# A change to a kernel

A Trainium2 kernel in raw Bass for eight cores. Each change is traced through the code before it is run; then its result is given, and at the end why.

## The inputs

The reference program's inputs, by name, type and shape, before any split over the cores:

~~~text
L0_attn_hidden_states: float32 [4, 2048, 2048]
L0_attn_Wq: float32 [2048, 2048]
L0_attn_bq: float32 [2048]
L0_attn_Wk: float32 [512, 2048]
L0_attn_bk: float32 [512]
L0_attn_Wv: float32 [512, 2048]
L0_attn_bv: float32 [512]
L0_attn_Wo: float32 [2048, 2048]
L0_ffn_down_w: float32 [2048, 1024]
L0_ffn_down_b: float32 [1024]
L0_ffn_up_w: float32 [1024, 2048]
L0_ffn_up_b: float32 [2048]
L0_ffn_router_w: float32 [2048, 8]
L0_ffn_router_b: float32 [8]
L0_ffn_shared_w1: float32 [1024, 1024]
L0_ffn_shared_b1: float32 [1024]
L0_ffn_shared_w2: float32 [1024, 1024]
L0_ffn_shared_b2: float32 [1024]
L0_ffn_core_w: float32 [2048, 2048]
L0_ffn_core_b: float32 [2048]
L0_ffn_e0_w1: float32 [1024, 1024]
L0_ffn_e0_b1: float32 [1024]
L0_ffn_e0_w2: float32 [1024, 1024]
L0_ffn_e0_b2: float32 [1024]
L0_ffn_e1_w1: float32 [1024, 2048]
L0_ffn_e1_b1: float32 [2048]
L0_ffn_e1_w2: float32 [2048, 1024]
L0_ffn_e1_b2: float32 [1024]
L0_ffn_e2_w1: float32 [1024, 3072]
L0_ffn_e2_b1: float32 [3072]
L0_ffn_e2_w2: float32 [3072, 1024]
L0_ffn_e2_b2: float32 [1024]
L0_ffn_e3_w1: float32 [1024, 4096]
L0_ffn_e3_b1: float32 [4096]
L0_ffn_e3_w2: float32 [4096, 1024]
L0_ffn_e3_b2: float32 [1024]
L0_ffn_e4_w1: float32 [1024, 1024]
L0_ffn_e4_b1: float32 [1024]
L0_ffn_e4_w2: float32 [1024, 1024]
L0_ffn_e4_b2: float32 [1024]
L0_ffn_e5_w1: float32 [1024, 2048]
L0_ffn_e5_b1: float32 [2048]
L0_ffn_e5_w2: float32 [2048, 1024]
L0_ffn_e5_b2: float32 [1024]
L0_ffn_e6_w1: float32 [1024, 3072]
L0_ffn_e6_b1: float32 [3072]
L0_ffn_e6_w2: float32 [3072, 1024]
L0_ffn_e6_b2: float32 [1024]
L0_ffn_e7_w1: float32 [1024, 4096]
L0_ffn_e7_b1: float32 [4096]
L0_ffn_e7_w2: float32 [4096, 1024]
L0_ffn_e7_b2: float32 [1024]
~~~

## The kernel

This version passes the check below.

~~~python
import numpy as np
import ml_dtypes
import concourse.bass as bass
import concourse.mybir as mybir
from concourse.bass_utils import run_bass_kernel_spmd
F32 = mybir.dt.float32
BF16 = mybir.dt.bfloat16
I32 = mybir.dt.int32
AF = mybir.ActivationFunctionType
ALU = mybir.AluOpType
AX = mybir.AxisListType
HID = 2048
T = 1024
L = 1024
NE = 8
HE = [1024, 2048, 3072, 4096, 1024, 2048, 3072, 4096]
NCH = [h // 128 for h in HE]
CH_BASE = np.cumsum([0] + NCH).tolist()
NCH_TOT = sum(NCH)
EPS_ATTN = 1e-6
EPS_LN = 1e-5
CAP = [448, 320, 256, 192, 448, 320, 256, 192]
STRIDE = 1032
GROUPS = [(e, g) for e in range(NE) for g in range(HE[e] // 1024)]
NG = len(GROUPS)
WQ0, WO0, DN0, SW1, CO0 = 2, 6, 10, 12, 13
EX0 = 17
SW2 = EX0 + 2 * NG
UP0 = SW2 + 1
NBLK = UP0 + 2
class Count:
    def __init__(self, handle):
        self.h = handle
        self.v = 0
class Lane:
    def __init__(self, count):
        self.count = count
        self.q = []
        self.seen = {}
    def after(self, *toks):
        for tok in toks:
            if tok is None:
                continue
            c, val = tok
            if self.seen.get(id(c), 0) >= val:
                continue
            self.seen[id(c)] = val
            self.q.append(lambda eng, h=c.h, val=val: eng.wait_ge(h, val))
    def do(self, fn, *toks):
        self.after(*toks)
        self.q.append(fn)
    def step(self, fn, *toks):
        self.after(*toks)
        c = self.count
        c.v += 1
        self.q.append(lambda eng, h=c.h: fn(eng).then_inc(h, 1))
        return (c, c.v)
    def dma(self, c, out, in_, *toks):
        self.after(*toks)
        c.v += 16
        self.q.append(lambda eng, h=c.h: eng.dma_start(out, in_).then_inc(h, 16))
        return (c, c.v)
    def branch(self, count):
        kept = (self.q, self.seen, self.count)
        self.q, self.seen, self.count = [], dict(self.seen), count
        return kept
    def join(self, kept, flag):
        body = self.q
        self.q, self.seen, self.count = kept
        def run_if(eng):
            reg = eng.value_load(flag)
            with eng.If(reg > 0):
                for it in body:
                    it(eng)
        self.q.append(run_if)
    def run(self, eng):
        for it in self.q:
            it(eng)
def build_nc():
    C = CAP
    nc = bass.Bass("TRN2", target_bir_lowering=False,
                   detect_race_conditions=False)
    def din(name, shape, dt=F32):
        return nc.dram_tensor(name, list(shape), dt, kind="ExternalInput")
    wts = din("wts", (NBLK, 4, 128, 2048))
    x4 = din("x4", (4, 4, 128, 2048))
    bq_t = din("bq_t", (128, 16))
    bk_b = din("bk_b", (128, 512))
    bv_b = din("bv_b", (128, 512))
    down_b_t = din("down_b_t", (128, 8))
    up_b_t = din("up_b_t", (128, 16))
    core_b_t = din("core_b_t", (128, 16))
    b1_t = din("b1_t", (128, NCH_TOT + 8))
    b2all = din("b2all", (9, L))
    rw32 = din("rw32", (128, 512))
    rb_b = din("rb_b", (128, 64))
    cst_f = din("cst_f", (128, 488))
    cst_h = din("cst_h", (128, 384), BF16)
    sel_h = din("sel_h", (48, 2048), BF16)
    out = nc.dram_tensor("out", [HID, T], F32, kind="ExternalOutput")
    xg = nc.dram_tensor("xg", [NE * STRIDE, L], BF16, kind="Internal")
    yd = nc.dram_tensor("yd", [NE * STRIDE, L], F32, kind="Internal")
    import contextlib
    stx = contextlib.ExitStack()
    def sb(name, shape, dt):
        return stx.enter_context(nc.sbuf_tensor(name, list(shape), dt))
    def cnt(name):
        return Count(stx.enter_context(nc.semaphore(name)))
    bank = [stx.enter_context(nc.psum_tensor(f"bk{i}", [128, 512], F32))
            for i in range(8)]
    bankh = [b.bitcast(BF16) for b in bank]
    rA = sb("rA", (128, 16384), F32)
    rB = sb("rB", (128, 8192), F32)
    rC = sb("rC", (128, 8192), F32)
    rD = sb("rD", (128, 4096), F32)
    rE = sb("rE", (128, 4096), F32)
    rS = sb("rS", (128, 4096), F32)
    ms = sb("ms", (128, 6144), F32)
    smx = sb("smx", (128, 528), F32)
    def hv(t):
        return t[:].bitcast(BF16)
    slot = {
        "A0": hv(rA)[:, 0:8192], "A1": hv(rA)[:, 8192:16384],
        "A2": hv(rA)[:, 16384:24576], "A3": hv(rA)[:, 24576:32768],
        "B0": hv(rB)[:, 0:8192], "B1": hv(rB)[:, 8192:16384],
        "C0": hv(rC)[:, 0:8192], "C1": hv(rC)[:, 8192:16384],
        "D": hv(rD), "E": hv(rE), "S": hv(rS),
    }
    cin = {k: [cnt(f"c{k}_{q}") for q in range(4)] for k in slot}
    bqs = sb("bqs", (128, 16), F32)
    dbs = sb("dbs", (128, 8), F32)
    ubs = sb("ubs", (128, 16), F32)
    cbs = sb("cbs", (128, 16), F32)
    bsum = sb("bsum", (128, 16), F32)
    b1s = sb("b1s", (128, NCH_TOT + 8), F32)
    rbb = sb("rbb", (128, 64), F32)
    cf = sb("cf", (128, 488), F32)
    ch = sb("ch", (128, 384), BF16)
    epsc = sb("epsc", (128, 1), F32)
    wc = sb("wc", (128, 256), BF16)
    gat = sb("gat", (128, 16), F32)
    slt = sb("slt", (128, 16), I32)
    flg = sb("flg", (128, 1), I32)
    matf = cf[:, 0:128]
    selr = cf[:, 128:136]
    w8c = cf[:, 136:200]
    nct = cf[:, 200:264]
    sbase = cf[:, 264:336]
    capc = cf[:, 336:344]
    wct = cf[:, 344:472]
    idb = ch[:, 0:128]
    trib = ch[:, 128:256]
    oneb = ch[:, 256:384]
    kvaug = hv(smx)[:, 0:520]
    ksel = hv(smx)[:, 520:776]
    rws = smx[:, 0:512]
    def msl(a, n=512):
        return ms[:, a:a + n]
    cPE, cAC, cDV, cPO = cnt("cPE"), cnt("cAC"), cnt("cDV"), cnt("cPO")
    c_ld = cnt("c_ld")
    c_zf = cnt("c_zf")
    c_sel = cnt("c_sel")
    c_rw = cnt("c_rw")
    c_xr = [cnt(f"c_xr{i}") for i in range(4)]
    c_sc = cnt("c_sc")
    c_lx = [cnt(f"c_lx{i}") for i in range(4)]
    c_ys = [cnt(f"c_ys{i}") for i in range(4)]
    c_ga = [cnt(f"c_ga{i}") for i in range(2)]
    c_rr = cnt("c_rr")
    c_out = cnt("c_out")
    pe, ac, dv, po, sp = Lane(cPE), Lane(cAC), Lane(cDV), Lane(cPO), Lane(None)
    def load(name, blk, *free):
        po.after(*free)
        return [po.dma(cin[name][q], slot[name][:, q * 2048:(q + 1) * 2048],
                       wts.ap()[blk, q]) for q in range(4)]
    bfree = [None] * 8
    def mm(o, lt, r, a, z, skip=False):
        return lambda e: e.matmul(o, lt, r, start=a, stop=z,
                                  skip_group_check=skip)
    def tp(o, i, idn):
        return lambda e: e.transpose(o, i, idn)
    def act(o, i, f, bias=None, scale=None):
        kw = {}
        if bias is not None:
            kw["bias"] = bias
        if scale is not None:
            kw["scale"] = scale
        return lambda e: e.activation(o, i, f, **kw)
    def tt(o, a, b, op):
        return lambda e: e.tensor_tensor(o, a, b, op)
    def ts(o, a, s1, s2, o1, o2=None):
        if o2 is None:
            return lambda e: e.tensor_scalar(o, a, s1, None, o1)
        return lambda e: e.tensor_scalar(o, a, s1, s2, o1, o2)
    def stt(o, a, s, b, o1, o2):
        return lambda e: e.scalar_tensor_tensor(o, a, s, b, o1, o2)
    def cp(o, i):
        return lambda e: e.tensor_copy(o, i)
    def mset(o, val):
        return lambda e: e.memset(o, val)
    wk, xb, wv = [], [[], [], [], []], []
    for q in range(4):
        cs = slice(q * 2048, (q + 1) * 2048)
        wk.append(po.dma(cin["D"][q], slot["D"][:, cs], wts.ap()[0, q]))
        xb[2].append(po.dma(cin["A2"][q], slot["A2"][:, cs], x4.ap()[2, q]))
        wv.append(po.dma(cin["E"][q], slot["E"][:, cs], wts.ap()[1, q]))
    for b in (3, 0, 1):
        for q in range(4):
            cs = slice(q * 2048, (q + 1) * 2048)
            xb[b].append(po.dma(cin[f"A{b}"][q], slot[f"A{b}"][:, cs],
                                x4.ap()[b, q]))
    bkb, bvb = msl(0), msl(512)
    for s_, d_ in [(bk_b, bkb), (bv_b, bvb), (bq_t, bqs[:]), (down_b_t, dbs[:]),
                   (up_b_t, ubs[:]), (core_b_t, cbs[:]), (b1_t, b1s[:]),
                   (rb_b, rbb[:]), (cst_f, cf[:]), (cst_h, ch[:])]:
        t_ld = sp.dma(c_ld, d_, s_.ap())
    sel = ms[0:48, 4096:5120].bitcast(BF16)
    t_sel = sp.dma(c_sel, sel, sel_h.ap())
    zy = rC[:, 0:1024]
    zt = hv(rC)[:, 0:1024]
    dv.do(mset(epsc[:, 0:1], EPS_LN))
    t_zm = dv.step(mset(zy, 0.0))
    for e in range(NE):
        for r0 in range(0, C[e], 128):
            t_zf = sp.dma(c_zf, xg.ap()[e * STRIDE + r0:e * STRIDE + r0 + 128, :],
                          zt, t_zm)
    skr = [hv(rB)[:, i * 512:(i + 1) * 512] for i in range(8)]
    vr = [hv(rB)[:, 4096 + i * 520:4096 + (i + 1) * 520] for i in range(8)]
    ones4d = hv(rB)[:, 4096:4096 + 8 * 520].rearrange(
        "p (s g c) -> p s g c", g=4, c=130)[:, :, :, 128:130]
    t_one = dv.step(mset(ones4d, 1.0))
    t1 = [msl(1024), msl(1536)]
    t2 = [msl(2048), msl(2560)]
    t3 = [msl(3072), msl(3584)]
    t_sk = [None] * 16
    t_kv = [None] * 16
    t3_tok = [None, None]
    t2_tok = [None, None]
    def kv_evict(s, kb, vb, tk, tv):
        i = s % 2
        ring_free = t_kv[s - 8] if s >= 8 else None
        dv.after(t_ld)
        a = dv.step(tt(t1[i], bank[kb][:], bkb, ALU.add), tk)
        bfree[kb] = a
        m = dv.step(ts(t2[i], t1[i], 0.0, None, ALU.min), a, t2_tok[i])
        x = ac.step(act(t3[i], t2[i], AF.Exp), m, t3_tok[i])
        t2_tok[i] = x
        vd = vr[s % 8].rearrange("p (g c) -> p g c", c=130)[:, :, 0:128]
        v = dv.step(tt(vd, bank[vb][:].rearrange("p (g c) -> p g c", c=128),
                       bvb.rearrange("p (g c) -> p g c", c=128), ALU.add),
                    tv, ring_free, t_one)
        bfree[vb] = v
        t_sk[s] = dv.step(stt(skr[s % 8], t1[i], 0.0, t3[i], ALU.max, ALU.add),
                          x)
        t3_tok[i] = t_sk[s]
    def kv_state(s):
        pe.after(t_sk[s])
        if s == 0:
            pe.after(bfree[6], bfree[7])
        for g in range(4):
            f = mm(bank[6 + g // 2][:, (g % 2) * 130:(g % 2) * 130 + 129],
                   skr[s % 8][:, g * 128:(g + 1) * 128],
                   vr[s % 8][:, g * 130:g * 130 + 129],
                   s == 0 and g % 2 == 0, s == 15, True)
            if g == 3:
                t_kv[s] = pe.step(f)
            else:
                pe.do(f)
    xs = lambda b, jc, s: slot[f"A{b}"][:, jc * 512 + s * 128:
                                        jc * 512 + s * 128 + 128]
    wkc = lambda jc: slot["D"][:, jc * 512:(jc + 1) * 512]
    wvc = lambda jc: slot["E"][:, jc * 512:(jc + 1) * 512]
    tks, tvs = [None] * 4, [None] * 4
    for q in range(4):
        for wsl, wt, b0, tt_ in ((wkc, wk, 0, tks), (wvc, wv, 4, tvs)):
            pe.after(wt[q], xb[2][q])
            for s in range(4):
                for jc in range(4 * q, 4 * q + 4):
                    f = mm(bank[b0 + s][:], xs(2, jc, s), wsl(jc),
                           jc == 0, jc == 15)
                    if jc == 15:
                        tt_[s] = pe.step(f)
                    else:
                        pe.do(f)
    t_x2done = tvs[3]
    for s in range(4):
        kv_evict(s, s, 4 + s, tks[s], tvs[s])
    kv_next = 0
    t_x3done = None
    for n, b in enumerate((3, 0, 1)):
        pe.after(*xb[b])
        for s4 in range(4):
            s = 4 + 4 * n + s4
            kb = 2 * (s % 3)
            toks = []
            for wsl, bi in ((wkc, kb), (wvc, kb + 1)):
                pe.after(bfree[bi])
                for jc in range(16):
                    f = mm(bank[bi][:], xs(b, jc, s4), wsl(jc), jc == 0, jc == 15)
                    if jc == 15:
                        toks.append(pe.step(f))
                    else:
                        pe.do(f)
            kv_evict(s, kb, kb + 1, toks[0], toks[1])
            while kv_next <= s - 3:
                kv_state(kv_next)
                kv_next += 1
            if s == 7:
                t_x3done = toks[1]
    t_kvw = toks[1]
    sp.after(t_x2done)
    for e in range(NE):
        for r0 in range(C[e], STRIDE, 128):
            m = min(128, STRIDE - r0)
            t_zf = sp.dma(c_zf, yd.ap()[e * STRIDE + r0:e * STRIDE + r0 + m, :],
                          zy[0:m, :])
    QS = ["S", "A2", "A3", "C1"]
    wq = [None] * 4
    wq[0] = load("S", WQ0)
    wq[3] = load("C1", WQ0 + 3)
    wq[1] = load("A2", WQ0 + 1, t_x2done)
    wq[2] = load("A3", WQ0 + 2, t_x3done)
    OS = ["D", "E", "S", "B0"]
    wo = [None] * 4
    wo[0] = load("D", WO0, t_kvw)
    wo[1] = load("E", WO0 + 1, t_kvw)
    sq = lambda th, h: slot[f"B{th}"][:, h * 512:(h + 1) * 512]
    at = lambda th, h: slot[f"C{th}"][:, h * 512:(h + 1) * 512]
    rdn = [ms[0:48, 5120:5376].bitcast(BF16), ms[0:48, 5376:5632].bitcast(BF16)]
    rcp = ms[0:16, 5632:6144]
    bcs = [msl(0), msl(512)]
    dv.do(mset(ms[0:48, 5120:5632], 0.0))
    t_sq = [[None] * 16, [None] * 16]
    t_rd = [None, None]
    t_bcs = [None, None]
    t_ksel = None
    def kv_finish():
        for g in range(4):
            c = dv.step(cp(kvaug[:, g * 130:g * 130 + 129],
                           bank[6 + g // 2][:, (g % 2) * 130:(g % 2) * 130 + 129]),
                        t_kv[15])
        z = dv.step(mset(ksel, 0.0))
        bfree[6] = bfree[7] = c
        dv.after(z, c)
        for h in range(16):
            g = h // 4
            k = dv.step(cp(ksel[:, 17 * h:17 * h + 1],
                           kvaug[:, g * 130 + 128:g * 130 + 129]))
        return k
    def den_mm(th, h):
        pe.after(t_sq[th][h], t_ksel)
        if h == 0:
            pe.after(bfree[6 + th])
        f = mm(bank[6 + th][0:16, :], ksel[:, h * 16:h * 16 + 16], sq(th, h),
               h == 0, h == 15)
        return pe.step(f)
    def rden(th, tok):
        a = dv.step(ts(rcp, bank[6 + th][0:16, :], EPS_ATTN, None, ALU.add), tok)
        bfree[6 + th] = a
        b = dv.step(lambda e: e.reciprocal(rcp, rcp), a)
        c = dv.step(cp(rdn[th][0:16, :], rcp), b)
        t_rd[th] = dv.step(tt(rdn[th][32:48, :], rcp, rdn[th][0:16, :],
                              ALU.subtract), c)
    def attn_head(th, h):
        b = pe.step(mm(bank[5][:], sel[:, h * 128:(h + 1) * 128], rdn[th],
                       True, True), t_rd[th], t_sel, bfree[5])
        n = pe.step(mm(bank[4][:], kvaug[:, (h // 4) * 130:(h // 4) * 130 + 128],
                       sq(th, h), True, True), bfree[4])
        c = ac.step(act(bcs[h % 2], bank[5][:], AF.Copy), b, t_bcs[h % 2])
        bfree[5] = c
        t = dv.step(tt(at(th, h), bank[4][:], bcs[h % 2], ALU.mult), n, c, t_zf,
                    q_last[3])
        bfree[4] = t_bcs[h % 2] = t
        return n, t
    t_at = [[None] * 16, [None] * 16]
    t1_tok = [None, None]
    q_last = [None] * 4
    nq = 0
    for th in range(2):
        for f_ in range(16):
            bi = nq % 3
            i = nq % 2
            blk = f_ // 4
            pe.after(bfree[bi], wq[blk][f_ % 4], *xb[th])
            for jc in range(16):
                f = mm(bank[bi][:],
                       slot[QS[blk]][:, (f_ % 4) * 2048 + jc * 128:
                                     (f_ % 4) * 2048 + jc * 128 + 128],
                       slot[f"A{th}"][:, jc * 512:(jc + 1) * 512],
                       jc == 0, jc == 15)
                if jc == 15:
                    tq = pe.step(f)
                else:
                    pe.do(f)
            if th == 1 and f_ % 4 == 3:
                q_last[blk] = tq
            if th == 0 and f_ == 0:
                while kv_next < 16:
                    kv_state(kv_next)
                    kv_next += 1
                t_ksel = kv_finish()
            r = ac.step(act(t1[i], bank[bi][:], AF.Relu, bias=bqs[:, f_:f_ + 1]),
                        tq, t1_tok[i], t3_tok[i])
            m = dv.step(ts(t2[i], bank[bi][:], bqs[:, f_:f_ + 1], 0.0, ALU.add,
                           ALU.min), r, t2_tok[i])
            bfree[bi] = m
            x = ac.step(act(t3[i], t2[i], AF.Exp), m, t3_tok[i])
            t2_tok[i] = x
            ring_free = t_kv[15]
            t_sq[th][f_] = dv.step(tt(sq(th, f_), t1[i], t3[i], ALU.add), x,
                                   ring_free)
            t1_tok[i] = t3_tok[i] = t_sq[th][f_]
            nq += 1
            if f_ >= 2:
                td = den_mm(th, f_ - 2)
            if th == 1 and f_ >= 1:
                t_at[0][f_ - 1] = attn_head(0, f_ - 1)
        if th == 0:
            pend = [14, 15]
            for h in pend:
                td = den_mm(0, h)
            rden(0, td)
    t_at[0][15] = attn_head(0, 15)
    for h in (14, 15):
        td = den_mm(1, h)
    rden(1, td)
    t_qdone = tq
    wo[2] = load("S", WO0 + 2, q_last[0])
    wo[3] = load("B0", WO0 + 3, t_at[0][15][0], t_kv[15])
    y1 = lambda th, oc: rA[:, th * 8192 + oc * 512:th * 8192 + oc * 512 + 512]
    x2b = lambda th, oc: slot[f"B{1 - th}"][:, oc * 512:(oc + 1) * 512]
    gx2 = lambda th, oc: slot[f"C{th}"][:, oc * 512:(oc + 1) * 512]
    xr = [[rA[:, 12288 + i * 512:12288 + (i + 1) * 512] for i in range(4)],
          [msl(1024 + i * 512) for i in range(4)]]
    S1 = [rA[:, 14336:14848], msl(4096)]
    S2 = [rA[:, 14848:15360], msl(4608)]
    sqt = [msl(3072), msl(3584)]
    mean, rstd = msl(0), msl(512)
    tmp = [msl(5120), msl(5632)]
    t_sqt = [t3_tok[0], t3_tok[1]]
    t_xr = [None] * 4
    t_stat = [None, None]
    t_x2 = [[None] * 16, [None] * 16]
    t_x2b = [[None] * 16, [None] * 16]
    t_gx2 = [[None] * 16, [None] * 16]
    t_tmp = [None, None]
    t_mr = None
    wo_done = [[None] * 4, [None] * 4]
    def ln_stats(s1, s2, toks, after_mean):
        a = pe.step(mm(bank[6][:], matf, s1, True, True), bfree[6], *toks)
        b = pe.step(mm(bank[7][:], matf, s2, True, True), bfree[7])
        c = dv.step(cp(mean, bank[6][:]), a, after_mean)
        d = dv.step(tt(rstd, mean, mean, ALU.mult), c)
        e = dv.step(tt(rstd, bank[7][:], rstd, ALU.subtract), b, d)
        bfree[6], bfree[7] = c, e
        f = ac.step(act(rstd, rstd, AF.Sqrt, bias=epsc[:, 0:1]), e)
        return dv.step(lambda en: en.reciprocal(rstd, rstd), f), b
    def ln1_tile(th, oc):
        i = oc % 2
        a = dv.step(tt(tmp[i], y1(th, oc), mean, ALU.subtract), t_stat[th],
                    t_tmp[i])
        b = dv.step(tt(y1(th, oc), tmp[i], rstd, ALU.mult), a)
        t_tmp[i] = b
        t_x2[th][oc] = b
        t_x2b[th][oc] = ac.step(act(x2b(th, oc), y1(th, oc), AF.Copy), b,
                                wo_done[1][3] if th == 1 else t_at[1][15][0])
        t_gx2[th][oc] = ac.step(act(gx2(th, oc), y1(th, oc), AF.Gelu),
                                wo_done[th][3])
    nw = 0
    ys2 = [None, None]
    for th in range(2):
        for oc in range(16):
            bi = nw % 3
            blk = oc // 4
            i = oc % 2
            rb = oc % 4
            xtok = sp.dma(c_xr[rb], xr[th][rb],
                          x4.ap()[th, oc // 4, :, (oc % 4) * 512:(oc % 4) * 512 + 512],
                          t_xr[rb], q_last[2] if th == 0 else None,
                          t1_tok[0], t1_tok[1], t2_tok[0], t2_tok[1])
            pe.after(bfree[bi], wo[blk][oc % 4])
            for fc in range(16):
                if oc == 0:
                    pe.after(t_at[th][fc][1])
                f = mm(bank[bi][:],
                       slot[OS[blk]][:, (oc % 4) * 2048 + fc * 128:
                                     (oc % 4) * 2048 + fc * 128 + 128],
                       at(th, fc), fc == 0, fc == 15)
                if fc == 15:
                    tw = pe.step(f)
                else:
                    pe.do(f)
            if oc % 4 == 3:
                wo_done[th][blk] = tw
            ty = dv.step(tt(y1(th, oc), bank[bi][:], xr[th][rb], ALU.add), tw, xtok)
            bfree[bi] = t_xr[rb] = ty
            tq2 = ac.step(act(sqt[i], y1(th, oc), AF.Square), ty, t_sqt[i])
            if oc == 0:
                q0 = tq2
            elif oc == 1:
                s1t = dv.step(tt(S1[th], y1(th, 0), y1(th, 1), ALU.add), ty)
                s2t = dv.step(tt(S2[th], sqt[0], sqt[1], ALU.add), q0, tq2)
                t_sqt = [s2t, s2t]
            else:
                s1t = dv.step(tt(S1[th], S1[th], y1(th, oc), ALU.add), ty, s1t)
                s2t = dv.step(tt(S2[th], S2[th], sqt[i], ALU.add), tq2, s2t)
                t_sqt[i] = s2t
            nw += 1
            if th == 0:
                t_at[1][oc] = attn_head(1, oc)
            elif oc == 0:
                t_stat[0], _ = ln_stats(S1[0], S2[0], ys2[0], t_at[1][15][1])
            else:
                ln1_tile(0, oc - 1)
        ys2[th] = (s1t, s2t)
    ln1_tile(0, 15)
    dn = [load("D", DN0, wo_done[1][0]), load("E", DN0 + 1, wo_done[1][1])]
    t_rw = sp.dma(c_rw, rws, rw32.ap(), t_at[1][15][0])
    lgt = [msl(1024), msl(1536)]
    t_lg = [None, None]
    t_lgm = [None] * 8
    def router(th):
        pe.after(bfree[5], t_rw)
        for jc in range(16):
            q = jc % 4
            f = mm(bank[5][32 * q:32 * q + 32, :], rws[:, jc * 32:(jc + 1) * 32],
                   y1(th, jc), jc < 4, jc >= 12)
            pe.after(t_x2[th][jc])
            tr = pe.step(f)
        t_lg[th] = dv.step(cp(lgt[th], bank[5][:]), tr)
        bfree[5] = t_lg[th]
    def logits(th):
        if th == 0:
            pe.after(bfree[4])
        for k in range(4):
            ti = 4 * th + k
            t_lgm[ti] = pe.step(mm(bank[4][:, ti * 8:(ti + 1) * 8],
                                   lgt[th][:, k * 128:(k + 1) * 128], selr,
                                   ti == 0, ti == 7, True), t_lg[th])
    gT = lambda th, lc: slot["S"][:, th * 4096 + lc * 512:
                                  th * 4096 + (lc + 1) * 512]
    t_gT = [[None] * 8, [None] * 8]
    dn_last = [None, None]
    nd = 0
    def down_tile(th, lc):
        nonlocal nd
        bi = nd % 3
        blk = lc // 4
        pe.after(bfree[bi], dn[blk][lc % 4])
        for jc in range(16):
            pe.after(t_x2b[th][jc])
            f = mm(bank[bi][:],
                   slot["DE"[blk]][:, (lc % 4) * 2048 + jc * 128:
                                   (lc % 4) * 2048 + jc * 128 + 128],
                   x2b(th, jc), jc == 0, jc == 15)
            if jc == 15:
                td = pe.step(f)
            else:
                pe.do(f)
        dn_last[blk] = td
        t_gT[th][lc] = ac.step(act(gT(th, lc), bank[bi][:], AF.Gelu,
                                   bias=dbs[:, lc:lc + 1]), td,
                               wo_done[1][2])
        bfree[bi] = t_gT[th][lc]
        nd += 1
        return td
    grow = lambda ti: hv(ms)[:, ti * 1024:(ti + 1) * 1024]
    t_gr = [None] * 8
    def grow_tile(ti):
        th, k = ti // 4, ti % 4
        bi = 6 + ti % 2
        pe.after(bfree[bi])
        for lc in range(8):
            t = pe.step(tp(bankh[bi][:, lc * 128:(lc + 1) * 128],
                           gT(th, lc)[:, k * 128:(k + 1) * 128], idb),
                        t_gT[th][lc])
        t_gr[ti] = dv.step(cp(grow(ti), bankh[bi][:]), t, t_lgm[7],
                           t_tmp[0], t_tmp[1])
        bfree[bi] = t_gr[ti]
    router(0)
    for lc in range(2):
        down_tile(0, lc)
    t_stat[1], _ = ln_stats(S1[1], S2[1], ys2[1], t_tmp[1])
    for oc in range(16):
        ln1_tile(1, oc)
    logits(0)
    for lc in range(2, 8):
        t_d0 = down_tile(0, lc)
    router(1)
    sw1 = load("B1", SW1, t_d0)
    down_tile(1, 4)
    logits(1)
    for lc in (5, 6, 7):
        down_tile(1, lc)
    co = [None] * 4
    co[0] = load("E", CO0, dn_last[1])
    def r3(a):
        return a.rearrange("p (t e) -> p t e", e=8)
    def rt(i):
        return ms[:, 5120 + i * 64:5184 + i * 64]
    def bc(a):
        return a.unsqueeze(2).to_broadcast((128, 8, 8))
    lg, e1, mk1, lg2, mk2, wk_, pr, Mf = [rt(i) for i in range(8)]
    sl = ms[:, 5632:5704]
    m1 = ms[:, 5704:5712]
    m2 = ms[:, 5712:5720]
    mx = ms[:, 5720:5728]
    sm = ms[:, 5728:5736]
    p1 = ms[:, 5736:5744]
    t_e = ms[:, 5744:5752]
    sf = ms[:, 5752:5768]
    ov = ms[:, 5768:5776]
    ovm = ms[:, 5776:5777]
    M9 = ms[:, 5780:5816].bitcast(BF16)
    cM = ms[:, 5816:5852].bitcast(BF16)
    cMf = ms[:, 5860:5932]
    def d1(fn, *toks):
        nonlocal t_r
        t_r = dv.step(fn, t_r, *toks)
        return t_r
    t_r = None
    def red(o, a, op):
        return lambda e: e.tensor_reduce(o, r3(a), AX.X, op)
    def routing():
        nonlocal t_r
        d1(tt(lg, bank[4][:, 0:64], rbb[:], ALU.add), t_lgm[7], t_tmp[0], t_tmp[1])
        bfree[4] = t_r
        d1(tt(lg, lg, nct, ALU.add))
        d1(red(m1, lg, ALU.max))
        d1(tt(r3(e1), r3(lg), bc(m1), ALU.is_ge))
        d1(tt(wk_, e1, w8c, ALU.mult))
        d1(red(mx, wk_, ALU.max))
        d1(tt(r3(mk1), r3(wk_), bc(mx), ALU.is_equal))
        d1(stt(lg2, mk1, -1e30, lg, ALU.mult, ALU.add))
        d1(red(m2, lg2, ALU.max))
        d1(tt(r3(e1), r3(lg2), bc(m2), ALU.is_ge))
        d1(tt(wk_, e1, w8c, ALU.mult))
        d1(red(mx, wk_, ALU.max))
        d1(tt(r3(mk2), r3(wk_), bc(mx), ALU.is_equal))
        d1(tt(r3(pr), r3(lg), bc(m1), ALU.subtract))
        x = ac.step(act(pr, pr, AF.Exp), t_r)
        a = dv.step(tt(t_e, m2, m1, ALU.subtract))
        x2 = ac.step(act(t_e, t_e, AF.Exp), a)
        d1(tt(Mf, mk1, mk2, ALU.add))
        d1(mset(cMf, 0.0))
        for t in range(1, 9):
            d1(tt(cMf[:, t * 8:t * 8 + 8], cMf[:, t * 8 - 8:t * 8],
                  Mf[:, t * 8 - 8:t * 8], ALU.add))
        d1(cp(cM, cMf))
        d1(mset(M9, 0.0))
        tm = d1(cp(M9[:, 0:64], Mf))
        pe.do(mm(bank[3][:, 0:72], oneb, cM, True, False), tm, bfree[3])
        tr = pe.step(mm(bank[3][:, 0:72], trib, M9, False, True))
        d1(red(sm, pr, ALU.add), x)
        d1(lambda e: e.reciprocal(sm, sm))
        d1(tt(p1, t_e, sm, ALU.mult), x2)
        d1(tt(p1, p1, sm, ALU.subtract))
        x3 = ac.step(act(t_e, p1, AF.Exp), t_r)
        d1(tt(sl, bank[3][:, 0:72], sbase, ALU.add), tr)
        d1(tt(ov, bank[3][:, 64:72], capc, ALU.subtract))
        bfree[3] = t_r
        d1(tt(wk_, mk1, sl[:, 0:64], ALU.mult))
        d1(red(sf[:, 0:8], wk_, ALU.add))
        d1(tt(wk_, mk2, sl[:, 0:64], ALU.mult))
        d1(red(sf[:, 8:16], wk_, ALU.add))
        t_sl = d1(cp(slt[:], sf))
        d1(lambda e: e.tensor_reduce(ovm, ov, AX.X, ALU.max))
        d1(ts(ovm, ovm, 0.0, None, ALU.max))
        t_fl = d1(cp(flg[:], ovm))
        d1(ts(sm, t_e, 1.0, None, ALU.add), x3)
        d1(lambda e: e.reciprocal(sm, sm))
        g0 = gat[:, 0:8]
        g1 = gat[:, 8:16]
        d1(ts(g0, sm, 10.0, None, ALU.mult))
        d1(tt(g1, g0, t_e, ALU.mult))
        d1(tt(r3(e1), r3(mk1), bc(g0), ALU.mult))
        d1(tt(r3(wk_), r3(mk2), bc(g1), ALU.mult))
        d1(tt(e1, e1, wk_, ALU.add))
        wc3 = wc[:].rearrange("p (t k) -> p t k", k=32)
        d1(cp(wc3[:, :, 8:24], wct.rearrange("p (t k) -> p t k", k=16)))
        t_wc = d1(ts(wc3[:, :, 0:8], r3(e1), -1.0, 10.0, ALU.mult, ALU.add))
        return t_sl, t_fl, t_wc
    for ti in range(4):
        grow_tile(ti)
    t_sl, t_fl, t_wc = routing()
    for lc in range(4):
        t_d1 = down_tile(1, lc)
    co[1] = load("D", CO0 + 1, dn_last[0])
    Us = lambda th, hc: slot["B0"][:, th * 4096 + hc * 512:
                                   th * 4096 + (hc + 1) * 512]
    t_Us = [[None] * 8, [None] * 8]
    nsh = 0
    for hc in range(8):
        for th in range(2):
            bi = nsh % 3
            pe.after(bfree[bi], sw1[hc // 2])
            for lc in range(8):
                f = mm(bank[bi][:],
                       slot["B1"][:, (hc // 2) * 2048 + lc * 256 + (hc % 2) * 128:
                                  (hc // 2) * 2048 + lc * 256 + (hc % 2) * 128 + 128],
                       gT(th, lc), lc == 0, lc == 7)
                pe.after(t_gT[th][lc])
                if lc == 7:
                    tz = pe.step(f)
                else:
                    pe.do(f)
            t_Us[th][hc] = ac.step(act(Us(th, hc), bank[bi][:], AF.Gelu,
                                       bias=b1s[:, NCH_TOT + hc:NCH_TOT + hc + 1]),
                                   tz, t_d1)
            bfree[bi] = t_Us[th][hc]
            nsh += 1
        if hc in (1, 3, 5, 7):
            grow_tile(4 + hc // 2)
    t_sh1 = tz
    for ti in range(8):
        for k in range(2):
            po.after(t_gr[ti], t_sl, t_zf)
            c_sc.v += 16
            def scat(e, ti=ti, k=k):
                return e.indirect_dma_start(
                    xg.ap(), bass.IndirectOffsetOnAxis(
                        ap=slt[:, k * 8 + ti:k * 8 + ti + 1], axis=0),
                    grow(ti), None).then_inc(c_sc.h, 16)
            po.do(scat)
    t_sc = (c_sc, c_sc.v)
    CS = ["E", "D", "B1", "E"]
    co[2] = load("B1", CO0 + 2, t_sh1)
    t_yc = [[None] * 16, [None] * 16]
    co_last = [None] * 4
    nco = 0
    for oc in range(16):
        blk = oc // 4
        for th in range(2):
            bi = nco % 3
            pe.after(bfree[bi], co[blk][oc % 4])
            for jc in range(16):
                pe.after(t_gx2[th][jc])
                f = mm(bank[bi][:],
                       slot[CS[blk]][:, (oc % 4) * 2048 + jc * 128:
                                     (oc % 4) * 2048 + jc * 128 + 128],
                       gx2(th, jc), jc == 0, jc == 15)
                if jc == 15:
                    tc = pe.step(f)
                else:
                    pe.do(f)
            t_yc[th][oc] = dv.step(tt(y1(th, oc), y1(th, oc), bank[bi][:],
                                      ALU.add), tc, t_x2b[th][oc], t_gx2[th][oc])
            bfree[bi] = t_yc[th][oc]
            nco += 1
        if oc % 4 == 3:
            co_last[blk] = tc
        if oc == 3:
            co[3] = load("E", CO0 + 3, co_last[0])
    RING = ["B1", "E", "C0", "C1"]
    ring_free = [co_last[2], co_last[3], co_last[3], co_last[3]]
    order = [(0, 0)]
    for g in range(1, NG):
        order += [(g, 0), (g - 1, 1)]
    order.append((NG - 1, 1))
    wex = {}
    npos = 0
    def next_load(blk):
        nonlocal npos
        s = npos % 4
        npos += 1
        return s, load(RING[s], blk, ring_free[s])
    landing = [hv(ms)[:, 8192 + i * 1024:8192 + (i + 1) * 1024] for i in range(4)]
    Yacc = [msl(i * 1024, 1024) for i in range(4)]
    XgT = lambda b, lc, n: slot["S"][:, b * 4096 + lc * 512:b * 4096 + lc * 512 + n]
    Ub = lambda b, hc, a, n: slot["D"][:, b * 4096 + hc * 512 + a:
                                       b * 4096 + hc * 512 + a + n]
    def tiles(e):
        return [(r0, min(128, C[e] - r0)) for r0 in range(0, C[e], 128)]
    nland = 0
    t_land = [t_r, t_r, t_r, t_r]
    land_of = {}
    def xg_load(e):
        nonlocal nland
        for r0, m in tiles(e):
            i = nland % 4
            nland += 1
            tok = sp.dma(c_lx[i], landing[i][0:m, :],
                         xg.ap()[e * STRIDE + r0:e * STRIDE + r0 + m, :],
                         t_sc, t_land[i])
            land_of[(e, r0)] = (i, tok)
            t_land[i] = None
            xg_tr_plan.setdefault(e, []).append((r0, m, i, tok))
    xg_tr_plan = {}
    xgt_free = [t_sh1, t_sh1]
    t_xgt = {}
    ntr = 0
    def xg_transpose(e, last_gr):
        nonlocal ntr
        b = e % 2
        toks = []
        for r0, m, i, tok in xg_tr_plan[e]:
            bi = 6 + ntr % 2
            ntr += 1
            pe.after(bfree[bi], tok)
            for lc in range(8):
                t = pe.step(tp(bankh[bi][:, lc * 128:lc * 128 + m],
                               landing[i][0:m, lc * 128:(lc + 1) * 128],
                               idb[0:m, 0:m]))
            t_land[i] = t
            dst = slot["S"][:, b * 4096:(b + 1) * 4096].rearrange(
                "p (l n) -> p l n", n=512)[:, :, r0:r0 + m]
            src = bankh[bi].rearrange("p (l n) -> p l n", n=128)[:, :, 0:m]
            c = dv.step(cp(dst, src), t, xgt_free[b], *last_gr)
            bfree[bi] = c
            toks.append(c)
        t_xgt[e] = toks
    u_free = [co_last[1], co_last[1]]
    t_U = {}
    nz = 0
    nm = 0
    def gemm1(gi):
        nonlocal nz
        e, g = GROUPS[gi]
        s, ck = wex[(gi, 0)]
        for hc in range(8):
            bi = nz % 3
            nz += 1
            pe.after(bfree[bi], ck[hc // 2], *t_xgt[e])
            for lc in range(8):
                a = (hc // 2) * 2048 + lc * 256 + (hc % 2) * 128
                f = mm(bank[bi][:, 0:C[e]], slot[RING[s]][:, a:a + 128],
                       XgT(e % 2, lc, C[e]), lc == 0, lc == 7)
                if lc == 7:
                    tz = pe.step(f)
                else:
                    pe.do(f)
            col = CH_BASE[e] + g * 8 + hc
            t_U[(gi, hc)] = ac.step(act(Ub(gi % 2, hc, 0, C[e]),
                                        bank[bi][:, 0:C[e]], AF.Gelu,
                                        bias=b1s[:, col:col + 1]),
                                    tz, u_free[gi % 2])
            bfree[bi] = t_U[(gi, hc)]
        ring_free[s] = tz
        if g == HE[e] // 1024 - 1:
            xgt_free[e % 2] = tz
    t_ydma = [t_sc, t_sc, t_sc, t_sc]
    ytile = {}
    ny = 0
    t_y = {}
    def gemm2(gi):
        nonlocal nm, ny
        e, g = GROUPS[gi]
        last = g == HE[e] // 1024 - 1
        s, ck = wex[(gi, 1)]
        if g == 0:
            for r0, m in tiles(e):
                ytile[(e, r0)] = ny % 4
                ny += 1
        for lh in range(2):
            for r0, m in tiles(e):
                bi = 3 + nm % 3
                nm += 1
                yb = ytile[(e, r0)]
                pe.after(bfree[bi], ck[2 * lh], ck[2 * lh + 1])
                for hc in range(8):
                    a = (2 * lh + hc // 4) * 2048 + (hc % 4) * 512
                    pe.after(t_U[(gi, hc)])
                    f = mm(bank[bi][0:m, :], Ub(gi % 2, hc, r0, m),
                           slot[RING[s]][:, a:a + 512], hc == 0, hc == 7)
                    if hc == 7:
                        tm = pe.step(f)
                    else:
                        pe.do(f)
                dst = Yacc[yb][0:m, lh * 512:(lh + 1) * 512]
                if g == 0:
                    t = dv.step(cp(dst, bank[bi][0:m, :]), tm, t_ydma[yb])
                else:
                    t = dv.step(tt(dst, dst, bank[bi][0:m, :], ALU.add), tm,
                                t_y[(yb, lh)])
                bfree[bi] = t
                t_y[(yb, lh)] = t
        ring_free[s] = tm
        u_free[gi % 2] = tm
        return last
    def y_store(e):
        for r0, m in tiles(e):
            yb = ytile[(e, r0)]
            t_ydma[yb] = sp.dma(c_ys[yb],
                                yd.ap()[e * STRIDE + r0:e * STRIDE + r0 + m, :],
                                Yacc[yb][0:m, :], t_y[(yb, 0)], t_y[(yb, 1)])
    xg_load(0)
    xg_transpose(0, ())
    xg_load(1)
    for idx, (gi, kind) in enumerate(order):
        blk = EX0 + 2 * gi + kind
        wex[(gi, kind)] = next_load(blk)
        e, g = GROUPS[gi]
        ng = HE[e] // 1024
        if kind == 0:
            gemm1(gi)
            if g == ng - 1 and e + 1 < NE:
                xg_transpose(e + 1, ())
                if e + 2 < NE:
                    xg_load(e + 2)
        else:
            if gemm2(gi):
                y_store(e)
    t_lastmm = u_free[(NG - 1) % 2]
    sw2s, sw2 = next_load(SW2)
    up0s, up0 = next_load(UP0)
    up1s, up1 = next_load(UP0 + 1)
    t_yall = list(t_ydma)
    fPE, fAC, fDV = cnt("fPE"), cnt("fAC"), cnt("fDV")
    f_w = [cnt(f"f_w{q}") for q in range(4)]
    f_x = [cnt(f"f_x{i}") for i in range(4)]
    f_y = [cnt(f"f_y{i}") for i in range(4)]
    for ln in (pe, ac, dv, po, sp):
        ln.after(t_fl, t_zf)
    kept = [ln.branch(c) for ln, c in ((pe, fPE), (ac, fAC), (dv, fDV),
                                       (po, None), (sp, None))]
    def beyond():
        fb = list(bfree)
        w_free = t_lastmm
        xt_free = None
        uf = None
        yf = list(t_yall)
        lf = list(t_land)
        nzz = 0
        def fload(blk):
            po.after(w_free)
            return [po.dma(f_w[q], slot["C1"][:, q * 2048:(q + 1) * 2048],
                           wts.ap()[blk, q]) for q in range(4)]
        for e in range(NE):
            for c0 in range(C[e], STRIDE, 512):
                n = min(512, STRIDE - c0)
                tl = [(r, min(128, n - r)) for r in range(0, n, 128)]
                xt = []
                for i, (r, m) in enumerate(tl):
                    row = e * STRIDE + c0 + r
                    tok = sp.dma(f_x[i], landing[i][0:m, :],
                                 xg.ap()[row:row + m, :], lf[i])
                    bi = 6 + i % 2
                    pe.after(fb[bi], tok)
                    for lc in range(8):
                        t = pe.step(tp(bankh[bi][:, lc * 128:lc * 128 + m],
                                       landing[i][0:m, lc * 128:(lc + 1) * 128],
                                       idb[0:m, 0:m]))
                    lf[i] = t
                    dst = slot["S"][:, 0:4096].rearrange(
                        "p (l n) -> p l n", n=512)[:, :, r:r + m]
                    src = bankh[bi].rearrange("p (l n) -> p l n", n=128)[:, :, 0:m]
                    fb[bi] = dv.step(cp(dst, src), t, xt_free, t_lastmm)
                    xt.append(fb[bi])
                ya = {}
                for g in range(HE[e] // 1024):
                    gi = GROUPS.index((e, g))
                    ck = fload(EX0 + 2 * gi)
                    us = []
                    for hc in range(8):
                        bi = nzz % 3
                        nzz += 1
                        pe.after(fb[bi], ck[hc // 2], *xt)
                        for lc in range(8):
                            a = (hc // 2) * 2048 + lc * 256 + (hc % 2) * 128
                            f = mm(bank[bi][:, 0:n], slot["C1"][:, a:a + 128],
                                   XgT(0, lc, n), lc == 0, lc == 7)
                            if lc == 7:
                                w_free = pe.step(f)
                            else:
                                pe.do(f)
                        col = CH_BASE[e] + g * 8 + hc
                        u = ac.step(act(Ub(0, hc, 0, n), bank[bi][:, 0:n], AF.Gelu,
                                        bias=b1s[:, col:col + 1]), w_free, uf,
                                    t_lastmm)
                        fb[bi] = u
                        us.append(u)
                    xt_free = w_free
                    ck = fload(EX0 + 2 * gi + 1)
                    for lh in range(2):
                        for i, (r, m) in enumerate(tl):
                            bi = 3 + nzz % 3
                            nzz += 1
                            pe.after(fb[bi], ck[2 * lh], ck[2 * lh + 1], *us)
                            for hc in range(8):
                                a = (2 * lh + hc // 4) * 2048 + (hc % 4) * 512
                                f = mm(bank[bi][0:m, :], Ub(0, hc, r, m),
                                       slot["C1"][:, a:a + 512], hc == 0, hc == 7)
                                if hc == 7:
                                    w_free = pe.step(f)
                                else:
                                    pe.do(f)
                            dst = Yacc[i][0:m, lh * 512:(lh + 1) * 512]
                            if g == 0:
                                t = dv.step(cp(dst, bank[bi][0:m, :]), w_free, yf[i])
                            else:
                                t = dv.step(tt(dst, dst, bank[bi][0:m, :], ALU.add),
                                            w_free, ya[(i, lh)])
                            fb[bi] = t
                            ya[(i, lh)] = t
                    uf = w_free
                for i, (r, m) in enumerate(tl):
                    row = e * STRIDE + c0 + r
                    yf[i] = sp.dma(f_y[i], yd.ap()[row:row + m, :],
                                   Yacc[i][0:m, :], ya[(i, 0)], ya[(i, 1)])
        for ln in (pe, dv, po, ac):
            ln.after(*yf)
            ln.after(*[t for t in fb if t is not None and t[0] in (fDV, fAC)])
    beyond()
    for ln, k in zip((pe, ac, dv, po, sp), kept):
        ln.join(k, flg[0:1, 0:1])
    Rr = slot["C1"][:, 0:1024]
    coef = slot["C1"][0:17, 1024:2048]
    gb = [[rS[:, i * 2048:i * 2048 + 1024], rS[:, i * 2048 + 1024:i * 2048 + 2048]]
          for i in range(2)]
    t_R1 = po.dma(c_rr, Rr[8:17, :], b2all.ap(), t_lastmm)
    phr = yd.ap().rearrange("(e s) l -> e s l", s=STRIDE)[:, 0, :]
    po.after(*t_yall)
    t_R = po.dma(c_rr, Rr[0:8, :], phr)
    pe.after(t_wc, bfree[7])
    for ti in range(8):
        t = pe.step(tp(bankh[7][0:32, ti * 128:(ti + 1) * 128],
                       wc[:, ti * 32:(ti + 1) * 32], idb))
    t_co = dv.step(cp(coef, bankh[7][0:17, :]), t, t_lastmm)
    bfree[7] = t_co
    accb = [hv(ms)[:, 8192 + i * 1024:8192 + (i + 1) * 1024] for i in range(4)]
    t_acc = [None] * 8
    gb_free = [xgt_free[0], xgt_free[0]]
    accb_free = [t_land[i] for i in range(4)]
    def combine(ti):
        b = ti % 2
        po.after(gb_free[b], xgt_free[1], *t_yall)
        for k in range(2):
            c_ga[b].v += 16
            def gath(e, k=k):
                return e.indirect_dma_start(
                    gb[b][k], None, yd.ap(), bass.IndirectOffsetOnAxis(
                        ap=slt[:, k * 8 + ti:k * 8 + ti + 1], axis=0)
                ).then_inc(c_ga[b].h, 16)
            po.do(gath)
        tg = (c_ga[b], c_ga[b].v)
        a = ac.step(act(gb[b][0], gb[b][0], AF.Copy, scale=gat[:, ti:ti + 1]), tg)
        t_acc[ti] = dv.step(stt(accb[ti % 4], gb[b][1], gat[:, 8 + ti:9 + ti],
                                gb[b][0], ALU.mult, ALU.add), a, tg,
                            accb_free[ti % 4])
        gb_free[b] = t_acc[ti]
    moeT = lambda th, lc: slot["D"][:, th * 4096 + lc * 512:
                                    th * 4096 + (lc + 1) * 512]
    t_mo = [[None] * 8, [None] * 8]
    for ti in range(4):
        combine(ti)
    for th in range(2):
        for lc in range(8):
            pe.after(bfree[lc], sw2[lc // 2])
            for hc in range(8):
                a = (lc // 2) * 2048 + hc * 256 + (lc % 2) * 128
                pe.do(mm(bank[lc][:], slot[RING[sw2s]][:, a:a + 128], Us(th, hc),
                         hc == 0, False), t_Us[th][hc])
        pe.after(t_R, t_R1, t_co)
        for lc in range(8):
            pe.do(mm(bank[lc][:], Rr[0:17, lc * 128:(lc + 1) * 128],
                     coef[:, th * 512:(th + 1) * 512], False, False))
        for k in range(4):
            ti = 4 * th + k
            pe.after(t_acc[ti])
            for lc in range(8):
                f = mm(bank[lc][:, k * 128:(k + 1) * 128],
                       accb[k][:, lc * 128:(lc + 1) * 128], idb, False, k == 3)
                if k < 3 and lc < 7:
                    pe.do(f)
                    continue
                t = pe.step(f)
                if lc == 7:
                    accb_free[k] = t
                if k == 3:
                    if lc % 2 == 0:
                        bfree[lc] = ac.step(act(moeT(th, lc), bank[lc][:], AF.Copy,
                                                scale=0.1), t, t_lastmm)
                    else:
                        bfree[lc] = dv.step(ts(moeT(th, lc), bank[lc][:], 0.1, None,
                                               ALU.mult), t, t_lastmm)
                    t_mo[th][lc] = bfree[lc]
        if th == 0:
            for ti in range(4, 8):
                combine(ti)
    t_sh2 = t
    S1 = [msl(0), msl(512)]
    S2 = [msl(1024), msl(1536)]
    sqt = [msl(2048), msl(2560)]
    mean, rstd = msl(3072), msl(3584)
    tmp4 = [rB[:, i * 512:(i + 1) * 512] for i in range(8)]
    t_bs = dv.step(tt(bsum[:], ubs[:], cbs[:], ALU.add))
    t_sqt = [None, None]
    t_tm = [t_sh2] * 8
    ls = [None, None]
    t_stat = [None, None]
    def ln2_tile(th, oc):
        i = (th * 16 + oc) % 8
        a = po.step(tt(tmp4[i], y1(th, oc), mean, ALU.subtract), t_stat[th], t_tm[i])
        b = dv.step(tt(y1(th, oc), tmp4[i], rstd, ALU.mult), a)
        t_tm[i] = b
        sp.dma(c_out, out.ap()[oc * 128:(oc + 1) * 128, th * 512:(th + 1) * 512],
               y1(th, oc), b)
        return b
    ups = [(up0s, up0), (up1s, up1)]
    nu = 0
    dv.after(*t_yall)
    ac.after(*t_yall)
    po.after(*t_yall)
    for th in range(2):
        for oc in range(16):
            bi = nu % 5
            i = oc % 2
            s, ck = ups[oc // 8]
            pe.after(bfree[bi], ck[(oc % 8) // 2])
            for lc in range(8):
                a = ((oc % 8) // 2) * 2048 + lc * 256 + (oc % 2) * 128
                f = mm(bank[bi][:], slot[RING[s]][:, a:a + 128], moeT(th, lc),
                       lc == 0, lc == 7)
                pe.after(t_mo[th][lc])
                if lc == 7:
                    tu = pe.step(f)
                else:
                    pe.do(f)
            ty = dv.step(stt(y1(th, oc), bank[bi][:], bsum[:, oc:oc + 1],
                             y1(th, oc), ALU.add, ALU.add), tu, t_bs, t_yc[th][oc])
            bfree[bi] = ty
            tq2 = ac.step(act(sqt[i], y1(th, oc), AF.Square), ty, t_sqt[i])
            if oc == 0:
                q0 = tq2
            elif oc == 1:
                s1t = dv.step(tt(S1[th], y1(th, 0), y1(th, 1), ALU.add), ty)
                s2t = po.step(tt(S2[th], sqt[0], sqt[1], ALU.add), q0, tq2)
                t_sqt = [s2t, s2t]
            else:
                s1t = dv.step(tt(S1[th], S1[th], y1(th, oc), ALU.add), ty, s1t)
                s2t = po.step(tt(S2[th], S2[th], sqt[i], ALU.add), tq2, s2t)
                t_sqt[i] = s2t
            nu += 1
            if th == 1:
                if oc == 0:
                    t_stat[0], _ = ln_stats(S1[0], S2[0], ls[0], None)
                else:
                    tl_ = ln2_tile(0, oc - 1)
        ls[th] = (s1t, s2t)
    tl_ = ln2_tile(0, 15)
    t_stat[1], _ = ln_stats(S1[1], S2[1], ls[1], tl_)
    for oc in range(16):
        ln2_tile(1, oc)
    sp.after((c_out, c_out.v))
    with nc.Block("all") as blk:
        @blk.tensor
        def _(e):
            pe.run(e)
        @blk.scalar
        def _(e):
            ac.run(e)
        @blk.vector
        def _(e):
            dv.run(e)
        @blk.gpsimd
        def _(e):
            po.run(e)
        @blk.sync
        def _(e):
            sp.run(e)
    stx.close()
    nc.finalize()
    return nc
def _cols(m, k0, k, c0, n, cc):
    a = m[k0:k0 + k, c0:c0 + n].reshape(k // 128, 128, n // cc, cc)
    return a.transpose(2, 1, 0, 3).reshape(4, 128, 2048)
def _stage_weights(inp):
    f = np.ascontiguousarray
    g = lambda n: inp["L0_ffn_" + n]
    w = np.empty((NBLK, 4, 128, 2048), np.float32)
    for i, n in enumerate(("Wk", "Wv")):
        a = inp["L0_attn_" + n].T.reshape(4, 4, 128, 512)
        w[i] = a.transpose(0, 2, 1, 3).reshape(4, 128, 2048)
    wq, wo = inp["L0_attn_Wq"].T, inp["L0_attn_Wo"].T
    for i in range(4):
        w[WQ0 + i] = _cols(wq, 0, 2048, i * 512, 512, 128)
        w[WO0 + i] = _cols(wo, 0, 2048, i * 512, 512, 128)
        w[CO0 + i] = _cols(g("core_w"), 0, 2048, i * 512, 512, 128)
    for i in range(2):
        w[DN0 + i] = _cols(g("down_w"), 0, 2048, i * 512, 512, 128)
        w[UP0 + i] = _cols(g("up_w"), 0, 1024, i * 1024, 1024, 256)
    w[SW1] = _cols(g("shared_w1"), 0, 1024, 0, 1024, 256)
    w[SW2] = _cols(g("shared_w2"), 0, 1024, 0, 1024, 256)
    for i, (e, gr) in enumerate(GROUPS):
        w[EX0 + 2 * i] = _cols(g(f"e{e}_w1"), 0, 1024, gr * 1024, 1024, 256)
        a = g(f"e{e}_w2")[gr * 1024:(gr + 1) * 1024].reshape(2, 4, 128, 2, 512)
        w[EX0 + 2 * i + 1] = a.transpose(3, 0, 2, 1, 4).reshape(4, 128, 2048)
    m = {"wts": w}
    col = lambda a: f(a.reshape(-1, 128).T)
    m["bq_t"] = col(inp["L0_attn_bq"])
    m["bk_b"] = f(np.broadcast_to(inp["L0_attn_bk"], (128, 512)))
    m["bv_b"] = f(np.broadcast_to(inp["L0_attn_bv"], (128, 512)))
    m["down_b_t"] = col(g("down_b"))
    m["up_b_t"] = col(g("up_b"))
    m["core_b_t"] = col(g("core_b"))
    m["b1_t"] = f(np.concatenate([col(g(f"e{e}_b1")) for e in range(NE)]
                                 + [col(g("shared_b1"))], axis=1))
    m["b2all"] = f(np.stack([g(f"e{e}_b2") for e in range(NE)] + [g("shared_b2")]))
    rw = np.zeros((128, 16, 32), np.float32)
    rw[:, :, 0:8] = g("router_w").reshape(16, 128, 8).transpose(1, 0, 2)
    m["rw32"] = rw.reshape(128, 512)
    m["rb_b"] = f(np.broadcast_to(np.tile(g("router_b"), 8), (128, 64)))
    cost = np.array([2 * 1024 * h for h in HE], np.float32) * np.float32(1e-7)
    cf = np.zeros((128, 488), np.float32)
    cf[:, 0:128] = 1.0 / 2048
    for q in range(4):
        for e in range(8):
            cf[32 * q + e, 128 + e] = 1.0
    cf[:, 136:200] = np.tile(8.0 - np.arange(8), 8)
    cf[:, 200:264] = np.tile(-cost, 8)
    cf[:, 264:336] = np.tile(np.arange(8) * STRIDE + 1.0, 9)
    cf[:, 336:344] = np.array(CAP) - 1.0
    cf[:, 344:472] = np.tile(np.r_[np.full(8, 10.0), 1.0, np.zeros(7)], 8)
    m["cst_f"] = cf
    h = np.zeros((128, 384), np.float32)
    h[:, 0:128] = np.eye(128)
    h[:, 128:256] = np.triu(np.ones((128, 128)), 1)
    h[:, 256:384] = 1.0
    m["cst_h"] = h.astype(ml_dtypes.bfloat16)
    s = np.zeros((48, 16, 128), np.float32)
    for i in range(16):
        s[i, i, :] = 1.0
        s[32 + i, i, :] = 1.0
    m["sel_h"] = s.reshape(48, 2048).astype(ml_dtypes.bfloat16)
    return m
def kernel(**inputs):
    x = np.asarray(inputs["L0_attn_hidden_states"], dtype=np.float32)
    wmap = _stage_weights({k: np.asarray(v, dtype=np.float32)
                           for k, v in inputs.items()
                           if k != "L0_attn_hidden_states"})
    nc = build_nc()
    in_maps = []
    for c in range(8):
        b, half = c // 2, c % 2
        xt = x[b].T.reshape(4, 4, 128, 4, 512).transpose(3, 0, 2, 1, 4)
        if half:
            xt = xt[[2, 3, 0, 1]]
        im = dict(wmap)
        im["x4"] = np.ascontiguousarray(xt).reshape(4, 4, 128, 2048)
        in_maps.append(im)
    res = run_bass_kernel_spmd(nc, in_maps, core_ids=list(range(8)))
    y = np.empty((4, 2048, 2048), dtype=np.float32)
    for c in range(8):
        b, half = c // 2, c % 2
        y[b, half * 1024:(half + 1) * 1024, :] = res.results[c]["out"].T
    return y
~~~

## The check

Each version is built for the chip and then run in the instruction-level simulator with its race detector on. The run must end, and the outputs must be finite and agree with the reference within bounds. A version can fail by a data race, a semaphore race, a deadlock, NaN or inf, wrong values, a read of memory that it has not written, or a refusal by the build. The simulator fills memory that was never written with NaN and refuses most reads of bytes that still belong to an earlier tile. The race detector takes semaphore waits and drains, with what follows from them, as order. Queue order serves between TensorE's matmuls and transposes, except in the row-tile case below; on another engine it does not order a compute instruction's write after an earlier compute instruction's read, whatever the distance. It also counts as data races, when nothing orders them, two engines on one PSUM bank and 32-partition quadrant, reads included; two matmuls from different row tiles of one tiling mode into one bank and quadrant; and two Pool instructions in which different Q7 cores both read or both write the same 16 partitions, the cores being counted from each operand's start partition. A wait on an engine's compute instruction covers its earlier compute instructions. Most reads of SBUF or PSUM bytes last written under another tensor's name are refused, padding included.

## Change 1, to the kernel above

~~~diff
--- before.py
+++ after.py
@@ -19,7 +19,7 @@
 NCH_TOT = sum(NCH)
 EPS_ATTN = 1e-6
 EPS_LN = 1e-5
-CAP = [448, 320, 256, 192, 448, 320, 256, 192]
+CAP = [384, 256, 192, 128, 320, 256, 192, 128]
 STRIDE = 1032
 GROUPS = [(e, g) for e in range(NE) for g in range(HE[e] // 1024)]
 NG = len(GROUPS)
@@ -222,8 +222,9 @@
     t_zm = dv.step(mset(zy, 0.0))
     for e in range(NE):
         for r0 in range(0, C[e], 128):
-            t_zf = sp.dma(c_zf, xg.ap()[e * STRIDE + r0:e * STRIDE + r0 + 128, :],
-                          zt, t_zm)
+            m = min(128, C[e] - r0)
+            t_zf = sp.dma(c_zf, xg.ap()[e * STRIDE + r0:e * STRIDE + r0 + m, :],
+                          zt[0:m, :], t_zm)
     skr = [hv(rB)[:, i * 512:(i + 1) * 512] for i in range(8)]
     vr = [hv(rB)[:, 4096 + i * 520:4096 + (i + 1) * 520] for i in range(8)]
     ones4d = hv(rB)[:, 4096:4096 + 8 * 520].rearrange(
@@ -314,6 +315,8 @@
             m = min(128, STRIDE - r0)
             t_zf = sp.dma(c_zf, yd.ap()[e * STRIDE + r0:e * STRIDE + r0 + m, :],
                           zy[0:m, :])
+            t_zf = sp.dma(c_zf, xg.ap()[e * STRIDE + r0:e * STRIDE + r0 + m, :],
+                          zt[0:m, :])
     QS = ["S", "A2", "A3", "C1"]
     wq = [None] * 4
     wq[0] = load("S", WQ0)
~~~

### Trace

1. Hunks.
   - Hunk 1 lowers `CAP`. It feeds `C[e]`, `tiles(e)`, `capc` (CAP−1), both fill loops and the chunk loop of `beyond()`.
   - Hunk 2 clips the first `xg` fill to `m` rows (`zt[0:m,:]`, `c_zf`).
   - Hunk 3 adds a zero fill of `xg` rows C[e]..1031 beside the `yd` fill, on `c_zf`.

2. Capacity. The old sum is 2432; the new one is 384+256+192+128+320+256+192+128 = 1856. Top-2 of 1024 tokens gives 2048 rows, so on every core some count exceeds CAP−1, `flg` is positive and all five lanes take `beyond()`. Formerly that body could be skipped. It must now be right.

3. Does the overflow path read unwritten DRAM? It reads `xg` from C[e] to 1031.
   - e=0: fills at 0, 128, 256, then 384..1031, the last being 1024 with m=8.
   - e=2: 0..127, 128..191 (m=64), then 192, ..., 960 with m=72.
   - e=7: 0..127, then 128, ..., 1024 with m=8.

   Every row is filled exactly once and nothing crosses an expert. `yd` rows from C[e] are filled; those below come from `y_store`.

4. Are the fills ordered? Count of `c_zf`: 16 first fills, then 6+7+7+8+6+7+7+8 = 56 steps of two, in all 128 DMAs, value 2048. Every consumer of `t_zf` (`attn_head`, the scatter, the branch) is traced after the last fill, so each waits for the full 2048 and not an intermediate value. The source `zt` is rC[:,0:512]; its overwriter `at(0,h)` waits `t_zf`. `C1` starts at rC column 4096. Sync waits only `t_zm` and `t_x2done` for these, so no cycle forms. Scatter over zeroes is closed by `po.after(t_gr[ti], t_sl, t_zf)`.

5. Main ring with fewer tiles. Landing slots: e0 0,1,2; e1 3,0; e2 1,2; e3 3; e4 0,1,2; e5 3,0; e6 1,2; e7 3. Each `xg_load(e+2)` comes after `xg_transpose(e+1)`, so no slot is reused while its token is None, and all four `t_land` end as PE tokens. `ytile` follows the same sequence. Yacc 0 for e1 is written by `cp` with `t_ydma[0]`, set by `y_store(0)` earlier. All four entries hold real stores at the end.

6. Weights in the body. 40 expert loads put position 39 in C1; SW2, UP0 and UP1 go to B1, E and C0. `fload` writes C1 after `t_lastmm`, then after the latest `w_free`. GEMM 1 waits `ck[0..3]` over its eight hc; GEMM 2 waits all four. So each `f_w[q]` has one DMA in flight.

7. Body chunks. e=0: 648 rows, n=512 and 136 (128, 8). e=3: 904 rows, n=512 and 392 (128,128,128,8). e=4: 712 rows, n=512 and 200 (128,72). n never exceeds 512, one bank. For m=8 the transpose writes runs of 8 bf16 from 4-byte boundaries; the Trainium skill's PSUM page makes an even aligned run land in place. The copy reads only `[:, :, 0:m]`, and GEMM 1 reads only columns 0..n−1.

8. Reuse inside the body.
   - Landing DMA waits `lf[i]`; the transpose waits `tok`.
   - S is rewritten after `xt_free` and `t_lastmm`.
   - `Ub(0,...)` is rewritten after `uf`, the last GEMM 2 matmul.
   - Yacc i is restarted after `yf[i]`; accumulation waits `ya[(i, lh)]`.
   - Banks 0–2, 3–5 and 6–7 wait `fb[bi]`, seeded from `bfree`.

   Could the body's `yd` stores race the fill? No: sync ran `ln.after(t_fl, t_zf)` first.

9. After the join, can old tokens let Pool overwrite C1 or S too early? `t_R1` names only `t_lastmm`. The body ends with `ln.after(*yf)` for PE, Vector, Pool and Scalar. The last chunk (e=7, n=392) has four tiles, so `yf[3]` follows the final Vector add, which follows the final matmul; PE reads of C1, S, D and landing are covered. The full f_y counts also show the `yd` rows landed before the gathers; the skill's DMA page makes the full completion count the ordering. `fb` tokens cover the banks.

10. Values. Slots are base+1+rank, so a count c uses rows 1..c, and the flag rises exactly when c > CAP−1. Row 0 stays in the main part for `phr`. The body uses the same weights, `b1s` columns and bf16 stages; gathers use `slt` unchanged. Padding rows are zero, hence finite. Branch lanes restore `seen`, so a wait is only repeated.

11. Forecast. No fault is found. The riskiest new access is the now certain overflow read of `xg` rows from C[e] on, closed by the new fill and by `ln.after(t_fl, t_zf)`; next is reuse of C1 after the join, closed by `ln.after(*yf)`. What remains is the longer run and the branch being taken on all five engines. A pass is expected.

Verdict before the run: it passes the check (chance of passing: 82 in 100).

### Result

The version passed the check.

## Why change 1 passed

A near version produced NaN or inf:

~~~text
NonfiniteError: xg has 131072 nan elements, 100%
~~~

From that version to this one:

~~~diff
--- before.py
+++ after.py
@@ -223,6 +223,7 @@
     for e in range(NE):
         for r0 in range(0, C[e], 128):
-            t_zf = sp.dma(c_zf, xg.ap()[e * STRIDE + r0:e * STRIDE + r0 + 128, :],
-                          zt, t_zm)
+            m = min(128, C[e] - r0)
+            t_zf = sp.dma(c_zf, xg.ap()[e * STRIDE + r0:e * STRIDE + r0 + m, :],
+                          zt[0:m, :], t_zm)
     skr = [hv(rB)[:, i * 512:(i + 1) * 512] for i in range(8)]
     vr = [hv(rB)[:, 4096 + i * 520:4096 + (i + 1) * 520] for i in range(8)]
@@ -315,4 +316,6 @@
             t_zf = sp.dma(c_zf, yd.ap()[e * STRIDE + r0:e * STRIDE + r0 + m, :],
                           zy[0:m, :])
+            t_zf = sp.dma(c_zf, xg.ap()[e * STRIDE + r0:e * STRIDE + r0 + m, :],
+                          zt[0:m, :])
     QS = ["S", "A2", "A3", "C1"]
     wq = [None] * 4
~~~

The weak place is the overflow path. The new `CAP` sums to 1856 against 2048 routed rows, so `flg` is positive on every core and `beyond()` runs. It loads all `xg` rows from `C[e]` to 1031, whether a token was scattered there or not. The line that keeps this right is the added `t_zf = sp.dma(c_zf, xg.ap()[e * STRIDE + r0:e * STRIDE + r0 + m, :], zt[0:m, :])` in the `range(C[e], STRIDE, 128)` loop. It is ordered by `po.after(t_gr[ti], t_sl, t_zf)` before the scatter and by `ln.after(t_fl, t_zf)` before the branch.

The near version has no such fill. Its message counts 131072 NaN elements, 100%, which is 128 rows of 1024. That is one full overflow tile, likely one past the expert's last routed row; the message names neither expert nor rows. The rule comes from the check: never-written memory holds NaN.

The kernel before the change also lacks this fill. Its `CAP` sums to 2432, and the likely protection was that no count exceeded `CAP` minus 1, so `flg` stayed zero and the body was skipped. The counts themselves are not printed.

On a chip. No chip run of this version is shown, and a pass in the simulator leaves that open.

The trace in hindsight. The forecast was right. Steps 2 and 3 decided it: the overflow body is forced to run, and every `xg` row it reads has been filled. Step 4 supplied the order. Recounted: 1856 and 2432; 16 first fills and 56 double steps, so 128 DMAs and 2048; landing slots ending at 3 for e7; 20 groups and 40 expert loads; chunks of 512 with 136, 392 and 200. The result settles, for the simulator, the doubts in steps 8 and 9 about reuse of S, C1 and the banks inside the body and after the join. No step rested on left-out lines.

To carry over. When a capacity is cut so that a formerly skippable overflow path must run, check that every row that path reads, routed or not, is written first and that the fill is waited for before both the scatter and the branch.
